# A change to a kernel

A Trainium2 kernel in raw Bass. Each change is traced through the code before it is run; then its result is given, and at the end why.

## The inputs

From the reference program:

~~~python
kernel_name = 'mk_vit_tower_postln_d1_tok_img256_r4_0518bb'
~~~

The reference program's inputs, by name, type and shape:

~~~text
x: float32 [16, 1, 1024, 64]
L0_tok_d_gamma_batched: float32 [1024, 1024]
L0_tok_Wq: float32 [64, 64]
L0_tok_bq: float32 [64]
L0_tok_Wk: float32 [64, 64]
L0_tok_bk: float32 [64]
L0_tok_Wv: float32 [64, 64]
L0_tok_bv: float32 [64]
L0_tok_Wo: float32 [64, 64]
L0_tok_bo: float32 [64]
L0_tok_prelu_a: float32 []
L0_attn_conv_w: float32 [64, 64, 5]
L0_attn_conv_b: float32 [64]
L0_attn_sqrt_beta: float32 [1, 1, 64]
L0_attn_ln_w: float32 [64]
L0_attn_ln_b: float32 [64]
L0_attn_q_w: float32 [64, 64]
L0_attn_q_b: float32 [64]
L0_attn_k_w: float32 [64, 64]
L0_attn_k_b: float32 [64]
L0_attn_v_w: float32 [64, 64]
L0_attn_v_b: float32 [64]
L0_attn_out_w: float32 [64, 64]
L0_attn_out_b: float32 [64]
L0_attn_gammas: float32 [8, 1, 1]
L0_ffn_router_w: float32 [32, 64]
L0_ffn_router_b: float32 [32]
L0_ffn_W1: float32 [32, 64, 16]
L0_ffn_b1: float32 [32, 16]
L0_ffn_W2: float32 [32, 16, 64]
L0_ffn_b2: float32 [32, 64]
~~~

## The kernel

This version passes the check below. Parts that the changes do not touch are left out, as marked.

~~~python
import math
from contextlib import ExitStack
import concourse.bass as bass
from concourse import mybir
ALU = mybir.AluOpType
ACT = mybir.ActivationFunctionType
AX = mybir.AxisListType
F32 = mybir.dt.float32
BF16 = mybir.dt.bfloat16
DS = bass.ds
P = 128
B, T, D = 16, 1024, 64
NB = T // P
H, DK = 8, 8
TAPS = 5
E, HID = 32, 16
KP = 96
NPART = 3
VW = DK + 1
G = 2
HP = H // G
NSTEP = B * HP
ORDER = (7, 0, 6, 1, 5, 2, 4, 3)
UNITS = [(g, qb) for g in range(G) for qb in ORDER]
NU = len(UNITS)
HEADW = sum(P * (qb + 1) for qb in range(NB))
OFF = [P * qb * (qb + 1) // 2 for qb in range(NB)]
LAG = 2
GROUPS = [(u, j, min(4, qb + 1 - j)) for u, (g, qb) in enumerate(UNITS) for j in range(0, qb + 1, 4)]
NG = len(GROUPS)
NQ = NU // 4
MASKED = -1e32
LN_FLOOR = math.log(1e-5)
def alone(eng, sem):
    eng.sem_inc(sem("passed"), 1)
def setup_phase(nc, a, st, hold):
    ident, identb, maskb, pos, gam = hold["ident"], hold["identb"], hold["maskb"], hold["pos"], hold["gam"]
    with ExitStack() as c:
        sb = lambda n, s, d=F32: c.enter_context(nc.sbuf_tensor(n, s, d))
        sem = lambda n: c.enter_context(nc.semaphore(n))
        maskf = sb("maskf", [P, P])
        e = sb("gam_exp", [P, 4, H])
        par = sb("par", [P, H, 2])
        loaded, ab, ex, ln, sp, stored, rc = (sem("set_" + n) for n in
                                              ("loaded", "abs", "exp", "ln", "sp", "stored", "rc"))
        conv = sem("set_conv")
        with nc.Block() as block:
            @block.sync
            def _(sp_):
                sp_.dma_start(ident[:], a["c_ident"]).then_inc(loaded, 16)
                sp_.dma_start(maskf[:], a["c_mask"]).then_inc(loaded, 16)
                sp_.dma_start(pos[:], a["c_pos"]).then_inc(loaded, 16)
                sp_.dma_start(gam[:], a["gammas"]).then_inc(loaded, 16)
                sp_.wait_ge(sp, 4)
                with sp_.Fori(0, B) as b:
                    for s in range(HP):
                        sp_.dma_start(st["par"][DS(b * HP + s, 1)].rearrange("a p g k -> (a p) g k"),
                                      par[:, s * G:(s + 1) * G, :]).then_inc(stored, 16)
                sp_.wait_ge(stored, 16 * NSTEP)
            @block.vector
            def _(dve):
# ... lines 62 to 68 left out
                dve.tensor_scalar(par[:, :, 0], e[:, 3], -1.0, None, ALU.mult).then_inc(sp, 1)
                dve.reciprocal(e[:, 0], e[:, 3]).then_inc(sp, 1)
                dve.wait_ge(sp, 3)
                dve.scalar_tensor_tensor(par[:, :, 1], e[:, 0], LN_FLOOR ** 2, e[:, 0], ALU.mult, ALU.mult).then_inc(sp, 1)
            @block.scalar
            def _(act):
                act.wait_ge(ab, 1)
                act.activation(e[:, 1], e[:, 0], ACT.Exp, scale=-1.0).then_inc(ex, 1)
                act.wait_ge(ex, 1)
                act.activation(e[:, 2], e[:, 1], ACT.Ln, bias=1.0).then_inc(ln, 1)
def token_phase(nc, a, st, hold):
    ident = hold["ident"]
    with ExitStack() as c:
        sb = lambda n, s, d=F32: c.enter_context(nc.sbuf_tensor(n, s, d))
        names = {}
        def sem(n):
            if n not in names:
                names[n] = c.enter_context(nc.semaphore("a_" + n))
            return names[n]
# ... lines 88 to 111 left out
        qk = sb("qk", [P, T])
# ... lines 113 to 115 left out
        p0, p1, p2, p3 = (c.enter_context(nc.psum_tensor(f"pa{i}", [P, T], F32)) for i in range(4))
# ... lines 117 to 141 left out
                            sp.dma_start(st["qk"][DS(b * D, D), w, r], part[w * D:(w + 1) * D, r, :]).then_inc(sem("qk_stored"), 16)
# ... lines 143 to 146 left out
            def _(pool):
                with pool.Fori(0, B) as b:
                    pool.wait_ge(sem("h1"), b + 1)
                    alone(pool, sem)
                    pool.tensor_copy(h1[:, :, 1, :], h1[:, :, 0, :]).then_inc(sem("h1_twice"), 1)
                    pool.wait_ge(sem("part0"), b + 1 + 1)
                    pool.tensor_tensor(rest[:], qk[:], part[:, 0, :], ALU.subtract).then_inc(sem("rest"), 1)
# ... lines 154 to 179 left out
                        dve.wait_ge(sem("scores"), NB * b + s + 1)
# ... lines 181 to 262 left out
                            last.then_inc(sem("scores"), 1)
# ... lines 264 to 302 left out
def attention_phase(nc, a, st, hold):
    ident, identb, maskb, pos = hold["ident"], hold["identb"], hold["maskb"], hold["pos"]
    with ExitStack() as c:
        sb = lambda n, s, d=F32: c.enter_context(nc.sbuf_tensor(n, s, d))
        names = {}
        def sem(n):
            if n not in names:
                names[n] = c.enter_context(nc.semaphore("b_" + n))
            return names[n]
        qs = [[sb(f"qs{p}{g}", [KP, T], BF16) for g in range(G)] for p in range(2)]
        ks = [[sb(f"ks{p}{g}", [KP, T], BF16) for g in range(G)] for p in range(2)]
        xe = [sb(f"xe{p}", [P, G, HEADW]) for p in range(2)]
        vals = [sb(f"vals{p}", [P, NB, G * VW]) for p in range(2)]
        par = [sb(f"par{p}", [P, G, 2]) for p in range(2)]
        NSC = 3
        behind = sb("behind", [P, NSC, T // 2 + 1])
        negmax = sb("negmax", [P, 2, NU])
        rtot = sb("rtot", [P, 2, NU])
        max2 = sb("max2", [P, 2, NU])
        pt = [sb(f"pt{i}", [P, 512]) for i in range(2)]
        ot = [sb(f"ot{i}", [P, 512]) for i in range(2)]
        o = sb("o", [P, G, NB, VW])
        s1 = [c.enter_context(nc.psum_tensor(f"s1_{i}", [P, T], F32)) for i in range(2)]
        s2 = c.enter_context(nc.psum_tensor("s2", [P, T], F32))
        tp = c.enter_context(nc.psum_tensor("tp", [P, 512], F32))
        op = c.enter_context(nc.psum_tensor("op", [P, 512], F32))
        POOL_ODD = lambda u: u % 2 == 0
        NODD = sum(not POOL_ODD(u) for u in range(NU))
        width = lambda u: P * (UNITS[u][1] + 1)
        def span(p, u, k0=0, k1=None):
            g, qb = UNITS[u]
            return xe[p][:, g, OFF[qb] + k0:OFF[qb] + (width(u) if k1 is None else k1)]
        def plane(p, u, odd):
            g, qb = UNITS[u]
            return xe[p][:, g, OFF[qb] + odd:OFF[qb] + width(u):2]
        def tail(u, shift):
            h = width(u) // 2
            return behind[:, u % NSC, T // 2 - h + shift:T // 2 + shift]
        def scores(pe, dst, p, u):
            g, qb = UNITS[u]
            w = width(u)
            q = qs[p][g][:, qb * P:(qb + 1) * P]
            for lo in range(0, w, 512):
                hi = min(lo + 512, w)
                pe.matmul(dst[:, lo:hi], q, ks[p][g][:, lo:hi], start=True, stop=hi < w)
            return pe.matmul(dst[:, w - P:w], identb[:], maskb[:], start=False, stop=True)
        def pe_front(pe, m, p, u, turn):
            g, qb = UNITS[u]
            if u % NB == 0:
                pe.wait_ge(sem(f"qk_loaded{g}{p}"), 32 * NPART * turn + 32 * NPART)
            if u >= 2 or not isinstance(m, int) or m > 0:
                pe.wait_ge(sem("exp1"), NU * m + u - 1)
            scores(pe, s1[u % 2], p, u).then_inc(sem("scores1"), 1)
        def pe_back_scores(pe, m, p, u):
            pe.wait_ge(sem("weighted"), NU * m + u + 1)
            scores(pe, s2, p, u).then_inc(sem("scores2"), 1)
        def pe_values(pe, m, p, k, turn):
            u, j0, n = GROUPS[k]
            g, qb = UNITS[u]
            pe.wait_ge(sem("exp2"), NG * m + k + 1)
            if k == 0:
                pe.wait_ge(sem(f"v_loaded{p}"), 32 * turn + 32)
            if j0 == 0 and u % 4 == 0:
                pe.wait_ge(sem("ot"), NQ * m + u // 4 + 1)
            for i in range(n):
                j = j0 + i
                last = pe.matmul(op[32 * i:32 * i + VW, (u % 4) * P:(u % 4 + 1) * P],
                                 vals[p][:, j, g * VW:(g + 1) * VW], pt[k % 2][:, i * P:(i + 1) * P],
                                 start=j0 == 0, stop=j + 4 > qb)
            last.then_inc(sem("products"), 1)
        def pe_back_products(pe, m, p, u, turn):
            for k, (gu, j0, n) in enumerate(GROUPS):
                if gu != u:
                    continue
                if j0 == 0:
                    pe.wait_ge(sem("shifted"), NU * m + u + 1)
                if k >= 1:
                    pe.wait_ge(sem("exp2"), NG * m + k)
                if j0 == 0 and (u == 0 or u % 4 == 2 and u > 4):
                    pe.wait_ge(sem("o"), NU * m + 4 * (u // 4) + 1)
                for i in range(n):
                    last = pe.transpose(tp[:, i * P:(i + 1) * P], span(p, u, (j0 + i) * P, (j0 + i + 1) * P), ident[:])
                last.then_inc(sem("transposed"), 1)
                if k >= 1:
                    pe_values(pe, m, p, k - 1, turn)
        def pe_out(pe, m, q):
            k = [i for i, (u, _, _) in enumerate(GROUPS) if u // 4 == q][-1]
            pe.wait_ge(sem("ot"), NQ * m + q + 1 + 1)
            done = [i for i, (u, _, _) in enumerate(GROUPS) if u <= min(4 * q + 5, NU - 1)][-1]
            pe.wait_ge(sem("exp2"), NG * m + done + 1)
            for i in range(4):
                last = pe.transpose(tp[:, i * P:(i + 1) * P], ot[q % 2][:, i * P:(i + 1) * P], ident[:])
            last.then_inc(sem("rows"), 1)
        def pe_step(pe, front, back, p, turn, bturn):
            for s in range(NU + LAG + 1):
                if back is not None and s - LAG >= 0 and s - LAG < NU:
                    u = s - LAG
                    pe_back_scores(pe, back, 1 - p, u)
                if front is not None and s < NU:
                    pe_front(pe, front, p, s, turn)
                u = s - LAG - 1
                if back is not None and 0 <= u < NU:
                    pe_back_products(pe, back, 1 - p, u, bturn)
                    if u % 4 == 1 and u > 4:
                        pe_out(pe, back, u // 4 - 1)
            if back is not None:
                pe_values(pe, back, 1 - p, NG - 1, bturn)
                pe_out(pe, back, NQ - 1)
        def act_step(act, front, back, p, turn, bturn):
            bp = 1 - p
            if back is not None:
                for g in range(G):
                    act.wait_ge(sem("clipped"), NU * back + NB * (g + 1))
                    act.activation(xe[bp][:, g, :], xe[bp][:, g, :], ACT.Sqrt).then_inc(sem("dist"), 1)
                for g in range(G):
                    act.wait_ge(sem("dist"), G * back + g + 1)
                    if g == 0:
                        act.wait_ge(sem(f"v_loaded{bp}"), 32 * bturn + 32)
                    act.activation(xe[bp][:, g, :], xe[bp][:, g, :], ACT.Exp, scale=par[bp][:, g, 0:1]).then_inc(sem("effect"), 1)
            for s in range(NU + LAG + 1):
                if front is not None and s < NU:
                    act.wait_ge(sem("negmax"), NU * front + s + 1)
                    act.activation(span(p, s), s1[s % 2][:, 0:width(s)], ACT.Exp, bias=negmax[:, p, s:s + 1]).then_inc(sem("exp1"), 1)
                u = s - LAG - 1
                if back is not None and 0 <= u < NU:
                    for k, (gu, j0, n) in enumerate(GROUPS):
                        if gu != u:
                            continue
                        act.wait_ge(sem("transposed"), NG * back + k + 1)
                        if k >= 2:
                            act.wait_ge(sem("products"), NG * back + k - 1)
                        act.activation(pt[k % 2][:, 0:n * P], tp[:, 0:n * P], ACT.Exp, scale=-1.0).then_inc(sem("exp2"), 1)
        def dve_out(dve, m, q):
            dve.wait_ge(sem("rows"), NQ * m + q + 1)
            if q == 0:
                dve.wait_ge(sem("o_stored"), 16 * m + 1)
            for i in range(4):
                g, qb = UNITS[4 * q + i]
                dve.tensor_reduce(o[:, g, qb, :], tp[:, i * P:(i + 1) * P].rearrange("p (j d) -> p d j", d=32)[:, 0:VW, 0:min(4, qb + 1)],
                                  AX.X, ALU.add).then_inc(sem("o"), 1)
        def dve_ot(dve, m, q):
            k = [i for i, (u, _, _) in enumerate(GROUPS) if u // 4 == q][-1]
            dve.wait_ge(sem("products"), NG * m + k + 1)
            dve.tensor_copy(ot[q % 2][:], op[:]).then_inc(sem("ot"), 1)
        def dve_step(dve, front, back, p, turn, bturn):
            bp = 1 - p
            for s in range(NU + LAG + 3):
                if front is not None and s < NU:
                    dve.wait_ge(sem("scores1"), NU * front + s + 1)
                    dve.tensor_reduce(negmax[:, p, s:s + 1], s1[s % 2][:, 0:width(s)], AX.X, ALU.max, negate=True).then_inc(sem("negmax"), 1)
                u = s - LAG
                if back is not None and 0 <= u < NU:
                    dve.wait_ge(sem("scores2"), NU * back + u + 1)
                    if u % NB == 0:
                        dve.wait_ge(sem("effect"), G * back + UNITS[u][0] + 1)
                    alone(dve, sem)
                    dve.tensor_tensor_reduce(out=span(bp, u), in0=span(bp, u), in1=s2[:, 0:width(u)], scale=1.0, scalar=-3.4e38,
                                             op0=ALU.mult, op1=ALU.max, accum_out=max2[:, bp, u:u + 1]).then_inc(sem("weighted"), 1)
                u = s - 1
                if front is not None and 0 <= u < NU:
                    w = width(u)
                    g, qb = UNITS[u]
                    dve.wait_ge(sem("exp1"), NU * front + u + 1)
                    x = xe[p][:, g, :]
                    hi = OFF[qb] + w - 1
                    lo = OFF[qb] - 1
                    odd = x[:, hi:lo if lo >= 0 else None:-2]
                    even = x[:, hi - 1:lo if lo >= 0 else None:-2]
                    t = tail(u, 0)[:, ::-1]
                    dve.tensor_tensor_scan(t, odd, even, 0.0, ALU.add, ALU.add).then_inc(sem("scan"), 1)
                    dve.wait_ge(sem("scan"), NU * front + u + 1)
                    dve.reciprocal(rtot[:, p, u:u + 1], tail(u, 0)[:, 0:1]).then_inc(sem("rtot"), 1)
                u = s - 2
                if front is not None and 0 <= u < NU:
                    w = width(u)
                    if not POOL_ODD(u):
                        dve.wait_ge(sem("added"), NU * front + u + 1)
                        dve.tensor_tensor(plane(p, u, 1), tail(u, 1), pos[:, T - w + 1:T:2], ALU.mult).then_inc(sem("far_odd"), 1)
                    if u == 0:
                        dve.wait_ge(sem(f"v_loaded{p}"), 32 * turn + 32)
                    dve.wait_ge(sem("rtot"), NU * front + u + 1)
                    if not POOL_ODD(u):
                        dve.wait_ge(sem("far_odd"), NODD * front + sum(not POOL_ODD(v) for v in range(u + 1)))
                    dve.wait_ge(sem("far"), NU * front + u + 1)
                    dve.tensor_scalar(span(p, u), span(p, u), rtot[:, p, u:u + 1], par[p][:, UNITS[u][0], 1:2],
                                      ALU.mult, ALU.min).then_inc(sem("clipped"), 1)
                u = s - LAG - 1
                if back is not None and 0 <= u < NU:
                    if u % 4 == 0 and u > 0:
                        dve_ot(dve, back, u // 4 - 1)
                    if u % 4 == 1 and u > 4:
                        dve_out(dve, back, u // 4 - 1)
            if back is not None:
                dve_ot(dve, back, NQ - 1)
                dve_out(dve, back, NQ - 1)
        def pool_step(pool, front, back, p, turn, bturn):
            bp = 1 - p
            for s in range(NU + LAG + 3):
                u = s - 1
                if front is not None and 0 <= u < NU:
                    pool.wait_ge(sem("scan"), NU * front + u + 1)
                    pool.tensor_tensor(plane(p, u, 0), tail(u, 1), plane(p, u, 1), ALU.add).then_inc(sem("added"), 1)
                    w = width(u)
                    pool.wait_ge(sem("added"), NU * front + u + 1)
                    if POOL_ODD(u):
                        pool.tensor_tensor(plane(p, u, 1), tail(u, 1), pos[:, T - w + 1:T:2], ALU.mult)
                    pool.tensor_tensor(plane(p, u, 0), plane(p, u, 0), pos[:, T - w:T:2], ALU.mult).then_inc(sem("far"), 1)
                u = s - LAG
                if back is not None and 0 <= u < NU:
                    pool.wait_ge(sem("weighted"), NU * back + u + 1 + 1)
                    alone(pool, sem)
                    pool.tensor_scalar(span(bp, u), span(bp, u), -1.0, max2[:, bp, u:u + 1], ALU.mult, ALU.add).then_inc(sem("shifted"), 1)
        def loads(sp, m, p, first=False):
            for g in range(G):
                if not first:
                    sp.wait_ge(sem("scores2"), m * NU - 2 * NU + NB * (g + 1))
                head = st["qk"][DS((m * G + g) * DK, DK)].rearrange("d w r t -> w r d t")
                for r in range(NPART):
                    to = slice(r * NPART * DK, (r + 1) * NPART * DK)
                    sp.dma_start(qs[p][g][to, :], head[0, r].unsqueeze(0).to_broadcast([NPART, DK, T])).then_inc(sem(f"qk_loaded{g}{p}"), 16)
                    sp.dma_start(ks[p][g][to, :], head[1]).then_inc(sem(f"qk_loaded{g}{p}"), 16)
            if not first:
                sp.wait_ge(sem("products"), m * NG - NG)
            sp.dma_start(vals[p][:], st["v"][DS(m, 1)].rearrange("a p n w -> (a p) n w")).then_inc(sem(f"v_loaded{p}"), 16)
            sp.dma_start(par[p][:], st["par"][DS(m, 1)].rearrange("a p g k -> (a p) g k")).then_inc(sem(f"v_loaded{p}"), 16)
        def store(sp, m):
            sp.wait_ge(sem("o"), NU * m + NU + 1)
            sp.dma_start(st["o"][DS(m, 1)].rearrange("a p w -> (a p) w"), o[:].rearrange("p g n d -> p (g n d)")).then_inc(sem("o_stored"), 16)
        def steps(eng, step):
            step(eng, 0, None, 0, 0, None)
            with eng.Fori(0, (NSTEP - 2) // 2) as i:
                step(eng, i * 2 + 1, i * 2, 1, i, i)
                step(eng, i * 2 + 2, i * 2 + 1, 0, i + 1, i)
            step(eng, NSTEP - 1, NSTEP - 2, 1, NSTEP // 2 - 1, NSTEP // 2 - 1)
            step(eng, None, NSTEP - 1, 0, None, NSTEP // 2 - 1)
        with nc.Block() as block:
            @block.sync
            def _(sp):
                sp.sem_inc(sem("o_stored"), 1)
                sp.wait_ge(sem("pads"), 4 * G)
                loads(sp, 0, 0, first=True)
                loads(sp, 1, 1, first=True)
                with sp.Fori(0, (NSTEP - 2) // 2) as i:
                    loads(sp, i * 2 + 2, 0)
                    store(sp, i * 2)
                    loads(sp, i * 2 + 3, 1)
                    store(sp, i * 2 + 1)
                store(sp, NSTEP - 2)
                store(sp, NSTEP - 1)
                sp.wait_ge(sem("o_stored"), 16 * NSTEP + 1)
            @block.gpsimd
            def _(pool):
                steps(pool, pool_step)
            @block.vector
            def _(dve):
                for p in range(2):
                    for g in range(G):
                        dve.memset(qs[p][g][D:KP, :], 0.0).then_inc(sem("pads"), 1)
                        dve.memset(ks[p][g][D:KP, :], 0.0).then_inc(sem("pads"), 1)
                dve.memset(op[:], 0.0).then_inc(sem("cleared"), 1)
                dve.memset(behind[:, :, T // 2:T // 2 + 1], 0.0).then_inc(sem("cleared"), 1)
                dve.sem_inc(sem("weighted"), 1)
                dve.sem_inc(sem("ot"), 1)
                dve.sem_inc(sem("o"), 1)
                steps(dve, dve_step)
            @block.scalar
            def _(act):
                steps(act, act_step)
            @block.tensor
            def _(pe):
                pe.wait_ge(sem("cleared"), 2)
                steps(pe, pe_step)
def channel_phase(nc, a, st, hold, out):
    ident = hold["ident"]
    with ExitStack() as c:
        sb = lambda n, s, d=F32: c.enter_context(nc.sbuf_tensor(n, s, d))
        names = {}
        def sem(n):
            if n not in names:
                names[n] = c.enter_context(nc.semaphore("c_" + n))
            return names[n]
        NC = E * HID // P
# ... lines 585 to 611 left out
        q0, q1, q2, q3 = (c.enter_context(nc.psum_tensor(f"pc{i}", [P, T], F32)) for i in range(4))
        half = lambda t, i: t[:, i * 512:(i + 1) * 512]
        blk = lambda t, i, w=P: t[:, i * w:(i + 1) * w]
        rows = lambda t: t.rearrange("p (n d) -> p n d", d=D)
# ... lines 616 to 636 left out
                sp.sem_inc(sem("stored"), 1)
# ... lines 638 to 644 left out
                    sp.dma_start(out[DS(b, 1)].rearrange("a (n p) d -> (a p) n d", p=P), y[:]).then_inc(sem("stored"), 16)
                sp.wait_ge(sem("stored"), 16 * B + 1)
# ... lines 647 to 694 left out
                    dve.wait_ge(sem("stored"), 16 * b + 1)
# ... lines 696 to 774 left out
def program(nc, a, out):
    st = {
        "par": nc.dram_tensor("step_par", [NSTEP, P, G, 2], F32).ap(),
        "h1": nc.dram_tensor("tok_rows", [B, P, NB, D], F32).ap(),
        "v": nc.dram_tensor("value_rows", [NSTEP, P, NB, G * VW], F32).ap(),
        "qk": nc.dram_tensor("qk_parts", [B * H * DK, 2, NPART, T], BF16).ap(),
        "o": nc.dram_tensor("attended_rows", [NSTEP, P, G * NB * VW], F32).ap(),
    }
    with ExitStack() as c:
        hold = {
            "ident": c.enter_context(nc.sbuf_tensor("ident", [P, P], F32)),
            "identb": c.enter_context(nc.sbuf_tensor("identb", [P, P], BF16)),
            "maskb": c.enter_context(nc.sbuf_tensor("maskb", [P, P], BF16)),
            "pos": c.enter_context(nc.sbuf_tensor("pos", [P, T], F32)),
            "gam": c.enter_context(nc.sbuf_tensor("gam", [P, H], F32)),
# ... lines 790 to 794 left out
def kernel(**inputs):
# ... lines 796 to 813 left out
    arrays = {
# ... lines 815 to 818 left out
        "bo_row": padded(KP, np.tile(tok["bo"], NB)),
        "cb_row": padded(KP, np.tile(att["conv_b"], NB)),
# ... lines 821 to 844 left out
    a = {n: nc.dram_tensor("in_" + n, x.shape, mybir.dt.from_np(x.dtype), kind="ExternalInput").ap() for n, x in arrays.items()}
    out = nc.dram_tensor("out_rows", (B, T, D), F32, kind="ExternalOutput").ap()
# ... lines 847 to 850 left out
~~~

## The check

Each version is built for the chip and then run in the instruction-level simulator with its race detector on. The run must end, and the outputs must be finite and agree with the reference within bounds. A version can fail by a data race, a semaphore race, a deadlock, NaN or inf, wrong values, a read of memory that it has not written, or a refusal by the build. The simulator fills memory that was never written with NaN and refuses most reads of bytes that still belong to an earlier tile.

## Change 1, to the kernel above

~~~diff
--- before.py
+++ after.py
@@ -1,4 +1,5 @@
 import math
+from collections import namedtuple
 from contextlib import ExitStack
 import concourse.bass as bass
 from concourse import mybir
@@ -24,13 +25,31 @@
 UNITS = [(g, qb) for g in range(G) for qb in ORDER]
 NU = len(UNITS)
 HEADW = sum(P * (qb + 1) for qb in range(NB))
-OFF = [P * qb * (qb + 1) // 2 for qb in range(NB)]
-LAG = 2
-GROUPS = [(u, j, min(4, qb + 1 - j)) for u, (g, qb) in enumerate(UNITS) for j in range(0, qb + 1, 4)]
-NG = len(GROUPS)
+WIDTH = [P * (qb + 1) for g, qb in UNITS]
+START = [sum(WIDTH[:u]) for u in range(NU)]
+TILES = [(u, j, min(4, qb + 1 - j)) for u, (g, qb) in enumerate(UNITS) for j in range(0, qb + 1, 4)]
+NT = len(TILES)
 NQ = NU // 4
+SCAN, CLIP = 1, 2
+SQRT_SLOT = 4
+EFFECT = NU + SQRT_SLOT
+WEIGH = EFFECT + 2
+SUM = WEIGH + 1
+NBEHIND = 4
 MASKED = -1e32
 LN_FLOOR = math.log(1e-5)
+Group = namedtuple("Group", "n p turn")
+def POOL_ODD(u):
+    return u % 2 == 0
+NODD = sum(not POOL_ODD(u) for u in range(NU))
+def first(m):
+    return isinstance(m.n, int) and m.n == 0
+def last(m):
+    return isinstance(m.n, int) and m.n == NSTEP - 1
+def tiles_of(u):
+    return [k for k, tile in enumerate(TILES) if tile[0] == u]
+def head(t, g):
+    return t[:, g * HEADW:(g + 1) * HEADW]
 def alone(eng, sem):
     eng.sem_inc(sem("passed"), 1)
 def setup_phase(nc, a, st, hold):
@@ -40,7 +59,7 @@
         sem = lambda n: c.enter_context(nc.semaphore(n))
         maskf = sb("maskf", [P, P])
         e = sb("gam_exp", [P, 4, H])
-        par = sb("par", [P, H, 2])
+        par = sb("par", [P, 2, H])
         loaded, ab, ex, ln, sp, stored, rc = (sem("set_" + n) for n in
                                               ("loaded", "abs", "exp", "ln", "sp", "stored", "rc"))
         conv = sem("set_conv")
@@ -54,9 +73,10 @@
                 sp_.wait_ge(sp, 4)
                 with sp_.Fori(0, B) as b:
                     for s in range(HP):
-                        sp_.dma_start(st["par"][DS(b * HP + s, 1)].rearrange("a p g k -> (a p) g k"),
-                                      par[:, s * G:(s + 1) * G, :]).then_inc(stored, 16)
-                sp_.wait_ge(stored, 16 * NSTEP)
+                        for k in range(2):
+                            sp_.dma_start(st["par"][DS(b * HP + s, 1), k].rearrange("a p g -> (a p) g"),
+                                          par[:, k, s * G:(s + 1) * G]).then_inc(stored, 16)
+                sp_.wait_ge(stored, 16 * 2 * NSTEP)
             @block.vector
             def _(dve):
                 dve.wait_ge(loaded, 64)
@@ -66,10 +86,10 @@
                 dve.wait_ge(ln, 1)
                 dve.scalar_tensor_tensor(e[:, 3], gam[:], 0.0, e[:, 2], ALU.max, ALU.add).then_inc(sp, 1)
                 dve.wait_ge(sp, 1)
-                dve.tensor_scalar(par[:, :, 0], e[:, 3], -1.0, None, ALU.mult).then_inc(sp, 1)
+                dve.tensor_scalar(par[:, 0], e[:, 3], -1.0, None, ALU.mult).then_inc(sp, 1)
                 dve.reciprocal(e[:, 0], e[:, 3]).then_inc(sp, 1)
                 dve.wait_ge(sp, 3)
-                dve.scalar_tensor_tensor(par[:, :, 1], e[:, 0], LN_FLOOR ** 2, e[:, 0], ALU.mult, ALU.mult).then_inc(sp, 1)
+                dve.scalar_tensor_tensor(par[:, 1], e[:, 0], LN_FLOOR ** 2, e[:, 0], ALU.mult, ALU.mult).then_inc(sp, 1)
             @block.scalar
             def _(act):
                 act.wait_ge(ab, 1)
@@ -311,14 +331,12 @@
             return names[n]
         qs = [[sb(f"qs{p}{g}", [KP, T], BF16) for g in range(G)] for p in range(2)]
         ks = [[sb(f"ks{p}{g}", [KP, T], BF16) for g in range(G)] for p in range(2)]
-        xe = [sb(f"xe{p}", [P, G, HEADW]) for p in range(2)]
+        xe = [sb(f"xe{p}", [P, G * HEADW]) for p in range(2)]
         vals = [sb(f"vals{p}", [P, NB, G * VW]) for p in range(2)]
-        par = [sb(f"par{p}", [P, G, 2]) for p in range(2)]
-        NSC = 3
-        behind = sb("behind", [P, NSC, T // 2 + 1])
-        negmax = sb("negmax", [P, 2, NU])
-        rtot = sb("rtot", [P, 2, NU])
-        max2 = sb("max2", [P, 2, NU])
+        limit = [sb(f"limit{p}", [P, G]) for p in range(2)]
+        rate = [sb(f"rate{p}", [P, G]) for p in range(2)]
+        negmax, rtot, max2 = sb("negmax", [P, 2, NU]), sb("rtot", [P, 2, NU]), sb("max2", [P, 2, NU])
+        behind = sb("behind", [P, NBEHIND, T // 2 + 1])
         pt = [sb(f"pt{i}", [P, 512]) for i in range(2)]
         ot = [sb(f"ot{i}", [P, 512]) for i in range(2)]
         o = sb("o", [P, G, NB, VW])
@@ -326,229 +344,242 @@
         s2 = c.enter_context(nc.psum_tensor("s2", [P, T], F32))
         tp = c.enter_context(nc.psum_tensor("tp", [P, 512], F32))
         op = c.enter_context(nc.psum_tensor("op", [P, 512], F32))
-        POOL_ODD = lambda u: u % 2 == 0
-        NODD = sum(not POOL_ODD(u) for u in range(NU))
-        width = lambda u: P * (UNITS[u][1] + 1)
-        def span(p, u, k0=0, k1=None):
+        def group(i, c):
+            if isinstance(i, int) and not 0 <= 2 * i + c < NSTEP:
+                return None
+            return Group(i * 2 + c, c % 2, i + c // 2)
+        def at(i, c, s, delay):
+            d, u = divmod(s - delay, NU)
+            return group(i, c + d), u
+        def span(m, u, k0=0, k1=None):
+            return xe[m.p][:, START[u] + k0:START[u] + (WIDTH[u] if k1 is None else k1)]
+        def plane(m, u, odd):
+            return xe[m.p][:, START[u] + odd:START[u] + WIDTH[u]:2]
+        def tail(u, shift):
+            h = WIDTH[u] // 2
+            return behind[:, u % NBEHIND, T // 2 - h + shift:T // 2 + shift]
+        def scores(pe, dst, m, u):
             g, qb = UNITS[u]
-            return xe[p][:, g, OFF[qb] + k0:OFF[qb] + (width(u) if k1 is None else k1)]
-        def plane(p, u, odd):
-            g, qb = UNITS[u]
-            return xe[p][:, g, OFF[qb] + odd:OFF[qb] + width(u):2]
-        def tail(u, shift):
-            h = width(u) // 2
-            return behind[:, u % NSC, T // 2 - h + shift:T // 2 + shift]
-        def scores(pe, dst, p, u):
-            g, qb = UNITS[u]
-            w = width(u)
-            q = qs[p][g][:, qb * P:(qb + 1) * P]
+            w = WIDTH[u]
+            q = qs[m.p][g][:, qb * P:(qb + 1) * P]
             for lo in range(0, w, 512):
                 hi = min(lo + 512, w)
-                pe.matmul(dst[:, lo:hi], q, ks[p][g][:, lo:hi], start=True, stop=hi < w)
+                pe.matmul(dst[:, lo:hi], q, ks[m.p][g][:, lo:hi], start=True, stop=hi < w)
             return pe.matmul(dst[:, w - P:w], identb[:], maskb[:], start=False, stop=True)
-        def pe_front(pe, m, p, u, turn):
+        def pe_front(pe, m, u):
+            if u % NB == 0:
+                pe.wait_ge(sem(f"qk_loaded{UNITS[u][0]}{m.p}"), m.turn * 32 * NPART + 32 * NPART)
+            if not first(m) or u >= 2:
+                pe.wait_ge(sem("exp1"), m.n * NU + u - 1)
+            scores(pe, s1[u % 2], m, u).then_inc(sem("scores1"), 1)
+        def pe_back(pe, m, u):
+            pe.wait_ge(sem("weighted"), m.n * NU + u + 1)
+            scores(pe, s2, m, u).then_inc(sem("scores2"), 1)
+        def pe_values(pe, m, k):
+            u, j0, n = TILES[k]
             g, qb = UNITS[u]
-            if u % NB == 0:
-                pe.wait_ge(sem(f"qk_loaded{g}{p}"), 32 * NPART * turn + 32 * NPART)
-            if u >= 2 or not isinstance(m, int) or m > 0:
-                pe.wait_ge(sem("exp1"), NU * m + u - 1)
-            scores(pe, s1[u % 2], p, u).then_inc(sem("scores1"), 1)
-        def pe_back_scores(pe, m, p, u):
-            pe.wait_ge(sem("weighted"), NU * m + u + 1)
-            scores(pe, s2, p, u).then_inc(sem("scores2"), 1)
-        def pe_values(pe, m, p, k, turn):
-            u, j0, n = GROUPS[k]
-            g, qb = UNITS[u]
-            pe.wait_ge(sem("exp2"), NG * m + k + 1)
+            pe.wait_ge(sem("exp2"), m.n * NT + k + 1)
             if k == 0:
-                pe.wait_ge(sem(f"v_loaded{p}"), 32 * turn + 32)
+                pe.wait_ge(sem(f"v_loaded{m.p}"), m.turn * 16 + 16)
             if j0 == 0 and u % 4 == 0:
-                pe.wait_ge(sem("ot"), NQ * m + u // 4 + 1)
+                pe.wait_ge(sem("ot"), m.n * NQ + u // 4 + 1)
             for i in range(n):
                 j = j0 + i
                 last = pe.matmul(op[32 * i:32 * i + VW, (u % 4) * P:(u % 4 + 1) * P],
-                                 vals[p][:, j, g * VW:(g + 1) * VW], pt[k % 2][:, i * P:(i + 1) * P],
+                                 vals[m.p][:, j, g * VW:(g + 1) * VW], pt[k % 2][:, i * P:(i + 1) * P],
                                  start=j0 == 0, stop=j + 4 > qb)
             last.then_inc(sem("products"), 1)
-        def pe_back_products(pe, m, p, u, turn):
-            for k, (gu, j0, n) in enumerate(GROUPS):
-                if gu != u:
-                    continue
-                if j0 == 0:
-                    pe.wait_ge(sem("shifted"), NU * m + u + 1)
-                if k >= 1:
-                    pe.wait_ge(sem("exp2"), NG * m + k)
-                if j0 == 0 and (u == 0 or u % 4 == 2 and u > 4):
-                    pe.wait_ge(sem("o"), NU * m + 4 * (u // 4) + 1)
+        def pe_transposes(pe, m, before, u):
+            pe.wait_ge(sem("shifted"), m.n * NU + u + 1)
+            if u % 4 == 2 and (u > 2 or not first(m)):
+                pe.wait_ge(sem("o"), m.n * NU + 4 * (u // 4) + 1)
+            for k in tiles_of(u):
+                _, j0, n = TILES[k]
+                if not first(m) or k > 0:
+                    pe.wait_ge(sem("exp2"), m.n * NT + k)
                 for i in range(n):
-                    last = pe.transpose(tp[:, i * P:(i + 1) * P], span(p, u, (j0 + i) * P, (j0 + i + 1) * P), ident[:])
+                    last = pe.transpose(tp[:, i * P:(i + 1) * P], span(m, u, (j0 + i) * P, (j0 + i + 1) * P), ident[:])
                 last.then_inc(sem("transposed"), 1)
-                if k >= 1:
-                    pe_values(pe, m, p, k - 1, turn)
-        def pe_out(pe, m, q):
-            k = [i for i, (u, _, _) in enumerate(GROUPS) if u // 4 == q][-1]
-            pe.wait_ge(sem("ot"), NQ * m + q + 1 + 1)
-            done = [i for i, (u, _, _) in enumerate(GROUPS) if u <= min(4 * q + 5, NU - 1)][-1]
-            pe.wait_ge(sem("exp2"), NG * m + done + 1)
+                if k > 0:
+                    pe_values(pe, m, k - 1)
+                elif before is not None:
+                    pe_values(pe, before, NT - 1)
+        def pe_rows(pe, m, q, read):
+            pe.wait_ge(sem("ot"), m.n * NQ + q + 1 + 1)
+            pe.wait_ge(sem("exp2"), m.n * NT + read)
             for i in range(4):
                 last = pe.transpose(tp[:, i * P:(i + 1) * P], ot[q % 2][:, i * P:(i + 1) * P], ident[:])
             last.then_inc(sem("rows"), 1)
-        def pe_step(pe, front, back, p, turn, bturn):
-            for s in range(NU + LAG + 1):
-                if back is not None and s - LAG >= 0 and s - LAG < NU:
-                    u = s - LAG
-                    pe_back_scores(pe, back, 1 - p, u)
-                if front is not None and s < NU:
-                    pe_front(pe, front, p, s, turn)
-                u = s - LAG - 1
-                if back is not None and 0 <= u < NU:
-                    pe_back_products(pe, back, 1 - p, u, bturn)
-                    if u % 4 == 1 and u > 4:
-                        pe_out(pe, back, u // 4 - 1)
-            if back is not None:
-                pe_values(pe, back, 1 - p, NG - 1, bturn)
-                pe_out(pe, back, NQ - 1)
-        def act_step(act, front, back, p, turn, bturn):
-            bp = 1 - p
-            if back is not None:
-                for g in range(G):
-                    act.wait_ge(sem("clipped"), NU * back + NB * (g + 1))
-                    act.activation(xe[bp][:, g, :], xe[bp][:, g, :], ACT.Sqrt).then_inc(sem("dist"), 1)
-                for g in range(G):
-                    act.wait_ge(sem("dist"), G * back + g + 1)
-                    if g == 0:
-                        act.wait_ge(sem(f"v_loaded{bp}"), 32 * bturn + 32)
-                    act.activation(xe[bp][:, g, :], xe[bp][:, g, :], ACT.Exp, scale=par[bp][:, g, 0:1]).then_inc(sem("effect"), 1)
-            for s in range(NU + LAG + 1):
-                if front is not None and s < NU:
-                    act.wait_ge(sem("negmax"), NU * front + s + 1)
-                    act.activation(span(p, s), s1[s % 2][:, 0:width(s)], ACT.Exp, bias=negmax[:, p, s:s + 1]).then_inc(sem("exp1"), 1)
-                u = s - LAG - 1
-                if back is not None and 0 <= u < NU:
-                    for k, (gu, j0, n) in enumerate(GROUPS):
-                        if gu != u:
-                            continue
-                        act.wait_ge(sem("transposed"), NG * back + k + 1)
-                        if k >= 2:
-                            act.wait_ge(sem("products"), NG * back + k - 1)
+        def pe_step(pe, i, c):
+            for s in range(NU):
+                m, u = at(i, c, s, 0)
+                if m:
+                    pe_front(pe, m, u)
+                m, u = at(i, c, s, WEIGH)
+                if m:
+                    pe_back(pe, m, u)
+                m, u = at(i, c, s, SUM)
+                before, _ = at(i, c, s, SUM + NU)
+                if m:
+                    pe_transposes(pe, m, before, u)
+                    if u % 4 == 1 and u > 1:
+                        pe_rows(pe, m, u // 4 - 1, tiles_of(u)[-1] + 1)
+                    elif u == 1 and before:
+                        pe_rows(pe, before, NQ - 1, NT + tiles_of(u)[-1] + 1)
+                elif before and last(before) and u == 0:
+                    pe_values(pe, before, NT - 1)
+                    pe_rows(pe, before, NQ - 1, NT)
+        def act_step(act, i, c):
+            for s in range(NU):
+                if s == SQRT_SLOT and group(i, c - 1):
+                    m = group(i, c - 1)
+                    for g in range(G):
+                        act.wait_ge(sem("clipped"), m.n * NU + NB * (g + 1))
+                        act.activation(head(xe[m.p], g), head(xe[m.p], g), ACT.Sqrt).then_inc(sem("dist"), 1)
+                m, u = at(i, c, s, EFFECT)
+                if m and u % 2 == 0:
+                    g = u // NB
+                    act.wait_ge(sem("dist"), m.n * G + g + 1)
+                    if u == 0:
+                        act.wait_ge(sem(f"rate_loaded{m.p}"), m.turn * 16 + 16)
+                    two = xe[m.p][:, START[u]:START[u + 1] + WIDTH[u + 1]]
+                    act.activation(two, two, ACT.Exp, scale=rate[m.p][:, g:g + 1]).then_inc(sem("effect"), 1)
+                m, u = at(i, c, s, 0)
+                if m:
+                    act.wait_ge(sem("negmax"), m.n * NU + u + 1)
+                    act.activation(span(m, u), s1[u % 2][:, 0:WIDTH[u]], ACT.Exp,
+                                   bias=negmax[:, m.p, u:u + 1]).then_inc(sem("exp1"), 1)
+                m, u = at(i, c, s, SUM)
+                if m:
+                    for k in tiles_of(u):
+                        n = TILES[k][2]
+                        act.wait_ge(sem("transposed"), m.n * NT + k + 1)
+                        if not first(m) or k >= 2:
+                            act.wait_ge(sem("products"), m.n * NT + k - 1)
                         act.activation(pt[k % 2][:, 0:n * P], tp[:, 0:n * P], ACT.Exp, scale=-1.0).then_inc(sem("exp2"), 1)
-        def dve_out(dve, m, q):
-            dve.wait_ge(sem("rows"), NQ * m + q + 1)
+        def dve_copy_products(dve, m, q):
+            dve.wait_ge(sem("products"), m.n * NT + tiles_of(4 * q + 3)[-1] + 1)
+            dve.tensor_copy(ot[q % 2][:], op[:]).then_inc(sem("ot"), 1)
+        def dve_rows(dve, m, q):
+            dve.wait_ge(sem("rows"), m.n * NQ + q + 1)
             if q == 0:
-                dve.wait_ge(sem("o_stored"), 16 * m + 1)
+                dve.wait_ge(sem("o_stored"), m.n * 16 + 1)
             for i in range(4):
                 g, qb = UNITS[4 * q + i]
                 dve.tensor_reduce(o[:, g, qb, :], tp[:, i * P:(i + 1) * P].rearrange("p (j d) -> p d j", d=32)[:, 0:VW, 0:min(4, qb + 1)],
                                   AX.X, ALU.add).then_inc(sem("o"), 1)
-        def dve_ot(dve, m, q):
-            k = [i for i, (u, _, _) in enumerate(GROUPS) if u // 4 == q][-1]
-            dve.wait_ge(sem("products"), NG * m + k + 1)
-            dve.tensor_copy(ot[q % 2][:], op[:]).then_inc(sem("ot"), 1)
-        def dve_step(dve, front, back, p, turn, bturn):
-            bp = 1 - p
-            for s in range(NU + LAG + 3):
-                if front is not None and s < NU:
-                    dve.wait_ge(sem("scores1"), NU * front + s + 1)
-                    dve.tensor_reduce(negmax[:, p, s:s + 1], s1[s % 2][:, 0:width(s)], AX.X, ALU.max, negate=True).then_inc(sem("negmax"), 1)
-                u = s - LAG
-                if back is not None and 0 <= u < NU:
-                    dve.wait_ge(sem("scores2"), NU * back + u + 1)
-                    if u % NB == 0:
-                        dve.wait_ge(sem("effect"), G * back + UNITS[u][0] + 1)
+        def dve_step(dve, i, c):
+            for s in range(NU):
+                m, u = at(i, c, s, 0)
+                if m:
+                    dve.wait_ge(sem("scores1"), m.n * NU + u + 1)
+                    dve.tensor_reduce(negmax[:, m.p, u:u + 1], s1[u % 2][:, 0:WIDTH[u]], AX.X, ALU.max,
+                                      negate=True).then_inc(sem("negmax"), 1)
+                m, u = at(i, c, s, WEIGH)
+                if m:
+                    dve.wait_ge(sem("effect"), m.n * (NU // 2) + u // 2 + 1)
+                    dve.wait_ge(sem("scores2"), m.n * NU + u + 1)
                     alone(dve, sem)
-                    dve.tensor_tensor_reduce(out=span(bp, u), in0=span(bp, u), in1=s2[:, 0:width(u)], scale=1.0, scalar=-3.4e38,
-                                             op0=ALU.mult, op1=ALU.max, accum_out=max2[:, bp, u:u + 1]).then_inc(sem("weighted"), 1)
-                u = s - 1
-                if front is not None and 0 <= u < NU:
-                    w = width(u)
-                    g, qb = UNITS[u]
-                    dve.wait_ge(sem("exp1"), NU * front + u + 1)
-                    x = xe[p][:, g, :]
-                    hi = OFF[qb] + w - 1
-                    lo = OFF[qb] - 1
-                    odd = x[:, hi:lo if lo >= 0 else None:-2]
-                    even = x[:, hi - 1:lo if lo >= 0 else None:-2]
-                    t = tail(u, 0)[:, ::-1]
-                    dve.tensor_tensor_scan(t, odd, even, 0.0, ALU.add, ALU.add).then_inc(sem("scan"), 1)
-                    dve.wait_ge(sem("scan"), NU * front + u + 1)
-                    dve.reciprocal(rtot[:, p, u:u + 1], tail(u, 0)[:, 0:1]).then_inc(sem("rtot"), 1)
-                u = s - 2
-                if front is not None and 0 <= u < NU:
-                    w = width(u)
+                    dve.tensor_tensor_reduce(out=span(m, u), in0=span(m, u), in1=s2[:, 0:WIDTH[u]], scale=1.0, scalar=-3.4e38,
+                                             op0=ALU.mult, op1=ALU.max, accum_out=max2[:, m.p, u:u + 1]).then_inc(sem("weighted"), 1)
+                scanned, u = at(i, c, s, SCAN)
+                if scanned:
+                    dve.wait_ge(sem("exp1"), scanned.n * NU + u + 1)
+                    dve.tensor_tensor_scan(tail(u, 0)[:, ::-1], plane(scanned, u, 1)[:, ::-1], plane(scanned, u, 0)[:, ::-1],
+                                           0.0, ALU.add, ALU.add).then_inc(sem("scan"), 1)
+                m, u = at(i, c, s, CLIP)
+                if m:
                     if not POOL_ODD(u):
-                        dve.wait_ge(sem("added"), NU * front + u + 1)
-                        dve.tensor_tensor(plane(p, u, 1), tail(u, 1), pos[:, T - w + 1:T:2], ALU.mult).then_inc(sem("far_odd"), 1)
+                        dve.wait_ge(sem("added"), m.n * NU + u + 1)
+                        dve.tensor_tensor(plane(m, u, 1), tail(u, 1), pos[:, T - WIDTH[u] + 1:T:2], ALU.mult).then_inc(sem("far_odd"), 1)
                     if u == 0:
-                        dve.wait_ge(sem(f"v_loaded{p}"), 32 * turn + 32)
-                    dve.wait_ge(sem("rtot"), NU * front + u + 1)
+                        dve.wait_ge(sem(f"limit_loaded{m.p}"), m.turn * 16 + 16)
+                    dve.wait_ge(sem("rtot"), m.n * NU + u + 1)
                     if not POOL_ODD(u):
-                        dve.wait_ge(sem("far_odd"), NODD * front + sum(not POOL_ODD(v) for v in range(u + 1)))
-                    dve.wait_ge(sem("far"), NU * front + u + 1)
-                    dve.tensor_scalar(span(p, u), span(p, u), rtot[:, p, u:u + 1], par[p][:, UNITS[u][0], 1:2],
+                        dve.wait_ge(sem("far_odd"), m.n * NODD + sum(not POOL_ODD(v) for v in range(u + 1)))
+                    dve.wait_ge(sem("far"), m.n * NU + u + 1)
+                    dve.tensor_scalar(span(m, u), span(m, u), rtot[:, m.p, u:u + 1], limit[m.p][:, UNITS[u][0]:UNITS[u][0] + 1],
                                       ALU.mult, ALU.min).then_inc(sem("clipped"), 1)
-                u = s - LAG - 1
-                if back is not None and 0 <= u < NU:
-                    if u % 4 == 0 and u > 0:
-                        dve_ot(dve, back, u // 4 - 1)
-                    if u % 4 == 1 and u > 4:
-                        dve_out(dve, back, u // 4 - 1)
-            if back is not None:
-                dve_ot(dve, back, NQ - 1)
-                dve_out(dve, back, NQ - 1)
-        def pool_step(pool, front, back, p, turn, bturn):
-            bp = 1 - p
-            for s in range(NU + LAG + 3):
-                u = s - 1
-                if front is not None and 0 <= u < NU:
-                    pool.wait_ge(sem("scan"), NU * front + u + 1)
-                    pool.tensor_tensor(plane(p, u, 0), tail(u, 1), plane(p, u, 1), ALU.add).then_inc(sem("added"), 1)
-                    w = width(u)
-                    pool.wait_ge(sem("added"), NU * front + u + 1)
+                if scanned:
+                    u = (s - SCAN) % NU
+                    dve.wait_ge(sem("scan"), scanned.n * NU + u + 1)
+                    dve.reciprocal(rtot[:, scanned.p, u:u + 1], tail(u, 0)[:, 0:1]).then_inc(sem("rtot"), 1)
+                m, u = at(i, c, s, SUM + 1)
+                before, _ = at(i, c, s, SUM + 1 + NU)
+                if u == 0 and before:
+                    dve_copy_products(dve, before, NQ - 1)
+                elif u % 4 == 0 and u > 0 and m:
+                    dve_copy_products(dve, m, u // 4 - 1)
+                if u == 1 and before:
+                    dve_rows(dve, before, NQ - 1)
+                elif u % 4 == 1 and u > 1 and m:
+                    dve_rows(dve, m, u // 4 - 1)
+        def pool_step(pool, i, c):
+            for s in range(NU):
+                m, u = at(i, c, s, WEIGH)
+                if m:
+                    pool.wait_ge(sem("weighted"), m.n * NU + u + 1 + 1)
+                    alone(pool, sem)
+                    pool.tensor_scalar(span(m, u), span(m, u), -1.0, max2[:, m.p, u:u + 1], ALU.mult, ALU.add).then_inc(sem("shifted"), 1)
+                m, u = at(i, c, s, SCAN)
+                if m:
+                    pool.wait_ge(sem("scan"), m.n * NU + u + 1)
+                    pool.tensor_tensor(plane(m, u, 0), tail(u, 1), plane(m, u, 1), ALU.add).then_inc(sem("added"), 1)
+                    pool.wait_ge(sem("added"), m.n * NU + u + 1)
                     if POOL_ODD(u):
-                        pool.tensor_tensor(plane(p, u, 1), tail(u, 1), pos[:, T - w + 1:T:2], ALU.mult)
-                    pool.tensor_tensor(plane(p, u, 0), plane(p, u, 0), pos[:, T - w:T:2], ALU.mult).then_inc(sem("far"), 1)
-                u = s - LAG
-                if back is not None and 0 <= u < NU:
-                    pool.wait_ge(sem("weighted"), NU * back + u + 1 + 1)
-                    alone(pool, sem)
-                    pool.tensor_scalar(span(bp, u), span(bp, u), -1.0, max2[:, bp, u:u + 1], ALU.mult, ALU.add).then_inc(sem("shifted"), 1)
-        def loads(sp, m, p, first=False):
-            for g in range(G):
-                if not first:
-                    sp.wait_ge(sem("scores2"), m * NU - 2 * NU + NB * (g + 1))
-                head = st["qk"][DS((m * G + g) * DK, DK)].rearrange("d w r t -> w r d t")
-                for r in range(NPART):
-                    to = slice(r * NPART * DK, (r + 1) * NPART * DK)
-                    sp.dma_start(qs[p][g][to, :], head[0, r].unsqueeze(0).to_broadcast([NPART, DK, T])).then_inc(sem(f"qk_loaded{g}{p}"), 16)
-                    sp.dma_start(ks[p][g][to, :], head[1]).then_inc(sem(f"qk_loaded{g}{p}"), 16)
-            if not first:
-                sp.wait_ge(sem("products"), m * NG - NG)
-            sp.dma_start(vals[p][:], st["v"][DS(m, 1)].rearrange("a p n w -> (a p) n w")).then_inc(sem(f"v_loaded{p}"), 16)
-            sp.dma_start(par[p][:], st["par"][DS(m, 1)].rearrange("a p g k -> (a p) g k")).then_inc(sem(f"v_loaded{p}"), 16)
-        def store(sp, m):
-            sp.wait_ge(sem("o"), NU * m + NU + 1)
-            sp.dma_start(st["o"][DS(m, 1)].rearrange("a p w -> (a p) w"), o[:].rearrange("p g n d -> p (g n d)")).then_inc(sem("o_stored"), 16)
+                        pool.tensor_tensor(plane(m, u, 1), tail(u, 1), pos[:, T - WIDTH[u] + 1:T:2], ALU.mult)
+                    pool.tensor_tensor(plane(m, u, 0), plane(m, u, 0), pos[:, T - WIDTH[u]:T:2], ALU.mult).then_inc(sem("far"), 1)
+        def load_qk(sp, m, g):
+            heads = st["qk"][DS((m.n * G + g) * DK, DK)].rearrange("d w r t -> w r d t")
+            for r in range(NPART):
+                to = slice(r * NPART * DK, (r + 1) * NPART * DK)
+                sp.dma_start(qs[m.p][g][to, :], heads[0, r].unsqueeze(0).to_broadcast([NPART, DK, T])).then_inc(sem(f"qk_loaded{g}{m.p}"), 16)
+                sp.dma_start(ks[m.p][g][to, :], heads[1]).then_inc(sem(f"qk_loaded{g}{m.p}"), 16)
+        def load_limit(sp, m):
+            sp.dma_start(limit[m.p][:], st["par"][DS(m.n, 1), 1].rearrange("a p g -> (a p) g")).then_inc(sem(f"limit_loaded{m.p}"), 16)
+        def load_rate(sp, m):
+            sp.dma_start(rate[m.p][:], st["par"][DS(m.n, 1), 0].rearrange("a p g -> (a p) g")).then_inc(sem(f"rate_loaded{m.p}"), 16)
+        def load_values(sp, m):
+            sp.dma_start(vals[m.p][:], st["v"][DS(m.n, 1)].rearrange("a p n w -> (a p) n w")).then_inc(sem(f"v_loaded{m.p}"), 16)
+        def sp_step(sp, i, c):
+            old, before, m, following = (group(i, c + d) for d in (-2, -1, 0, 1))
+            if following and before:
+                sp.wait_ge(sem("clipped"), before.n * NU + NU)
+                load_limit(sp, following)
+            if old and m:
+                sp.wait_ge(sem("scores2"), old.n * NU + NU)
+                load_qk(sp, m, 1)
+                sp.wait_ge(sem("effect"), old.n * (NU // 2) + NU // 2)
+                load_rate(sp, m)
+                sp.wait_ge(sem("products"), old.n * NT + NT)
+                load_values(sp, m)
+            if old:
+                sp.wait_ge(sem("o"), old.n * NU + NU + 1)
+                sp.dma_start(st["o"][DS(old.n, 1)].rearrange("a p w -> (a p) w"), o[:].rearrange("p g n d -> p (g n d)")).then_inc(sem("o_stored"), 16)
+            if following and before:
+                sp.wait_ge(sem("scores2"), before.n * NU + NB)
+                load_qk(sp, following, 0)
         def steps(eng, step):
-            step(eng, 0, None, 0, 0, None)
-            with eng.Fori(0, (NSTEP - 2) // 2) as i:
-                step(eng, i * 2 + 1, i * 2, 1, i, i)
-                step(eng, i * 2 + 2, i * 2 + 1, 0, i + 1, i)
-            step(eng, NSTEP - 1, NSTEP - 2, 1, NSTEP // 2 - 1, NSTEP // 2 - 1)
-            step(eng, None, NSTEP - 1, 0, None, NSTEP // 2 - 1)
+            step(eng, 0, 0)
+            step(eng, 0, 1)
+            with eng.Fori(0, (NSTEP - 4) // 2) as i:
+                step(eng, i, 2)
+                step(eng, i, 3)
+            for m in range(NSTEP - 2, NSTEP + 2):
+                step(eng, m // 2, m % 2)
         with nc.Block() as block:
             @block.sync
             def _(sp):
                 sp.sem_inc(sem("o_stored"), 1)
                 sp.wait_ge(sem("pads"), 4 * G)
-                loads(sp, 0, 0, first=True)
-                loads(sp, 1, 1, first=True)
-                with sp.Fori(0, (NSTEP - 2) // 2) as i:
-                    loads(sp, i * 2 + 2, 0)
-                    store(sp, i * 2)
-                    loads(sp, i * 2 + 3, 1)
-                    store(sp, i * 2 + 1)
-                store(sp, NSTEP - 2)
-                store(sp, NSTEP - 1)
+                for n in range(2):
+                    m = group(0, n)
+                    for g in range(G):
+                        load_qk(sp, m, g)
+                    load_limit(sp, m)
+                    load_rate(sp, m)
+                    load_values(sp, m)
+                steps(sp, sp_step)
                 sp.wait_ge(sem("o_stored"), 16 * NSTEP + 1)
             @block.gpsimd
             def _(pool):
@@ -774,7 +805,7 @@
     return slice(n * P, (n + 1) * P)
 def program(nc, a, out):
     st = {
-        "par": nc.dram_tensor("step_par", [NSTEP, P, G, 2], F32).ap(),
+        "par": nc.dram_tensor("step_par", [NSTEP, 2, P, G], F32).ap(),
         "h1": nc.dram_tensor("tok_rows", [B, P, NB, D], F32).ap(),
         "v": nc.dram_tensor("value_rows", [NSTEP, P, NB, G * VW], F32).ap(),
         "qk": nc.dram_tensor("qk_parts", [B * H * DK, 2, NPART, T], BF16).ap(),
~~~

### Trace

1. Hunks in order.
   - Constants: `OFF`, `LAG` and `GROUPS` go. `WIDTH`, `START`, `TILES`, `SQRT_SLOT = 4`, `EFFECT`, `WEIGH`, `SUM` and `NBEHIND = 4` arrive, with the `Group` tuple and its helpers.
   - `setup_phase`: `par` becomes [P, 2, H], with two stores per step and a `stored` wait of 16 * 2 * NSTEP.
   - `attention_phase` buffers: `xe` is flat, `limit`/`rate` replace `par`, and `behind` has four slots.
   - PE, ACT, DVE and Pool bodies are rebuilt around `at(i, c, s, delay)`, and the SP body around `group(i, c + d)`. They touch `s1`, `s2`, `tp`, `op`, `pt`, `ot` and `o`, and semaphores `exp1`, `exp2`, `ot`, `o`, `rows`, `products`, `effect`, `clipped`, `limit_loaded`, `rate_loaded` and `v_loaded`.
   - `steps`: two unrolled steps, a loop over c = 2, 3, then steps 62 to 65.
   - `program`: `step_par` becomes [NSTEP, 2, P, G].

2. Numbers. B = 16 and HP = 4 give NSTEP = 64. NU = 16, NQ = 4. Blocks 0 to 3 have one tile and 4 to 7 have two, so each g has 12 and NT = 24. EFFECT = 20, WEIGH = 22, SUM = 23. The loop has 30 trips and covers steps 2 to 61; steps 62 to 65 follow. The last group's final values fall at delay 39, step 65 slot 7, inside the range.

3. Space and operands. `behind` gains one slot of 513 fp32, 2052 bytes per partition, while `xe` keeps 2 * 9216 fp32. The attention buffers total far below 208 KiB. PSUM stays at 2 + 2 + 2 + 1 + 1 = 8 banks. Pool touches only `xe`, `behind`, `pos` and `max2`, all SBUF, as the Trainium skill's PSUM page requires of GpSimd.

4. Setup stores: are both halves of the new DRAM layout written? For k = 0 and 1, 2 * NSTEP stores of 16 reach 2048, the value awaited. `load_limit` reads index 1, written from `par[:, 1]`; `load_rate` reads index 0, holding the negated rate. The names and indices agree.

5. Can `behind` be overwritten too early? The scan of u runs in slot u + 1, and slot `u % 4` is reused at slot u + 5. In slot u + 2 DVE has waited for `rtot`, `far` and, for odd u, `far_odd`, which covers every reader. NU is a multiple of 4, so the rotation continues across groups.

6. Can `xe[p]` be overwritten by group m + 2? ACT writes unit u at relative slot 32 + u, having waited for `transposed` of the same unit at slot 23 + u. The same `START[u]` range is used by both, so this reuse is ordered.

7. Are `effect` counts right? `two` covers units u and u + 1, which are contiguous by `START`. Eight increments come per group, and DVE waits for `m.n * 8 + u // 2 + 1`. Unit 0 needs 1 and unit 15 needs 8. Sqrt of both heads precedes in slot 20 and waits for `clipped` 16, which DVE reaches in slot 17.

8. `pt` and `tp` across groups. Tile 0 of the next group writes `pt[0]` after `products` n * 24 - 1, so tile 22 is done; tile 1 waits for tile 23. NT is even, so parity holds. For `tp`, the `o` wait at u = 6 is n * 16 + 5: the initial 1 plus four reductions. At u = 2 it is n * 16 + 1, the whole previous group. Those waits cover the rows.

9. `first` and `last` with a loop value. In the loop's first trip c = 2 can name group 0 symbolically, but at SUM only for units 9 to 15, where the special cases do not apply. The `before` of slots 0 to 6 may be group -1; it is used only for u = 0 or u = 1, which fall at slots 7 and 8. No bad index comes from this.

10. PE against DVE around `op`. PE runs `m, u = at(i, c, s, SUM)`, so group 0 unit 4 is at slot 27, step 1 slot 11. `ORDER[4]` is 5, so unit 4 has two tiles with j0 = 0 and 4. Units 0 to 3 (blocks 7, 0, 6, 1) have 2 + 1 + 2 + 1 = 6 tiles, so unit 4 owns k = 6 and 7. PE issues transposes 6, values 5, transposes 7, values 6. Values 6 has `j0 == 0 and u % 4 == 0` and waits for `ot` at 0 + 1 + 1 = 2.

11. Where is `ot` brought to 2? The start gives `dve.sem_inc(sem("ot"), 1)`. The next increment is `dve_copy_products(dve, m, 0)`, called with `at(i, c, s, SUM + 1)` at u = 4, therefore slot 28, step 1 slot 12. Its own `products` wait is tile 5 + 1 = 6, which PE already supplied in slot 27.

12. Can DVE get to that copy while PE stands at values 6? DVE's slot 28 begins with the front of group 1 unit 12: `dve.wait_ge(sem("scores1"), m.n * NU + u + 1)`, which is 16 + 12 + 1 = 29. PE does `pe_front` first in each slot, so up to slot 27 it has issued 16 + 12 = 28 increments. The 29th is in PE slot 28, behind the blocked values 6. DVE waits on `scores1` 29 and PE waits on `ot` 2. Nobody else increments either semaphore.

13. Could another path release it? The engine streams take their waits in program order, and the copy comes after the front, weigh, scan and clip code of the same slot. ACT in slot 27 may finish tile 7, since `transposed` 8 is issued before values 6 and `products` 6 is met. That leads no further: ACT's slot 28 front needs `negmax` 29 from DVE. Pool in slot 28 needs DVE as well. The old code placed the copy at `s - LAG - 1`, the same slot as PE's transposes of that unit, where the front scores had already been issued; the new delay is one slot later. So the cycle closes.

14. Does the first group escape earlier? Values 0 of group 0, slot 23, asks `ot` 1, which the initial increment gives. Slots 24 to 26 ask nothing of `ot`. The first `rows` is in slot 28 on PE. So step 1 slot 11 is the first stop.

15. SP beforehand: in step 1, `clipped` 16 and `scores2` 8 are required, but the latter needs only slots to 29 and guards `qs[0][0]` properly. Its waits add no earlier fault.

16. Weighing: buffer reuse, counts and indices traced above are ordered. The PE/DVE cycle on `ot` and `scores1` depends on no timing and arrives in step 1, before any output of the attention phase is stored. Forecast: the kernel hangs there, with PE at `ot` 2 and DVE at `scores1` 29.

Verdict before the run: it deadlocks (chance of passing: 3 in 100).

### Result

The version deadlocked.

~~~text
DeadlockException: Deadlock detected!
simulate(): machine quiescent with 35 timeline(s) still parked — deadlock:
  core 0 I-1069: parked on SemWait { wait: SyncWait { sync_type: semaphore, id: 166, ant_name: Some("b_weighted"), wait_mode: sem_ge_imm, wait_value: Some(8), wait_reg: None }, receive_overhead_ns: 8 }
  core 0 I-2100: parked on SemWait { wait: SyncWait { sync_type: semaphore, id: 171, ant_name: Some("b_scores1"), wait_mode: sem_ge_imm, wait_value: Some(29), wait_reg: None }, receive_overhead_ns: 7 }
  core 0 I-3701: parked on SemWait { wait: SyncWait { sync_type: semaphore, id: 172, ant_name: Some("b_negmax"), wait_mode: sem_ge_imm, wait_value: Some(29), wait_reg: None }, receive_overhead_ns: 8 }
  core 0 I-4768: parked on SemWait { wait: SyncWait { sync_type: semaphore, id: 170, ant_name: Some("b_ot"), wait_mode: sem_ge_imm, wait_value: Some(2), wait_reg: None }, receive_overhead_ns: 29 }
[cut]
~~~

## Trying a fix

Steps 10 to 13 already found this fault. PE I-4768 parks at `b_ot` 2 before values of tile 6; DVE I-2100 parks at `b_scores1` 29. ACT's `b_negmax` 29 and Pool's `b_weighted` 8 follow. The copy must run at delay `SUM`, also for `before`.

~~~diff
--- before.py
+++ after.py
@@ -505,10 +505,12 @@
                     dve.wait_ge(sem("scan"), scanned.n * NU + u + 1)
                     dve.reciprocal(rtot[:, scanned.p, u:u + 1], tail(u, 0)[:, 0:1]).then_inc(sem("rtot"), 1)
-                m, u = at(i, c, s, SUM + 1)
-                before, _ = at(i, c, s, SUM + 1 + NU)
+                m, u = at(i, c, s, SUM)
+                before, _ = at(i, c, s, SUM + NU)
                 if u == 0 and before:
                     dve_copy_products(dve, before, NQ - 1)
                 elif u % 4 == 0 and u > 0 and m:
                     dve_copy_products(dve, m, u // 4 - 1)
+                m, u = at(i, c, s, SUM + 1)
+                before, _ = at(i, c, s, SUM + 1 + NU)
                 if u == 1 and before:
                     dve_rows(dve, before, NQ - 1)
~~~

In slot 27 PE issues its front scores and values 5 before it needs `ot` 2, so DVE can reach the copy and supply it. The same holds at u = 0 for the previous group. Rows stay one slot later, where PE's `o` wait follows that slot's scores. No count or space changes. The risk is a race or a group-boundary fault in later steps that the early deadlock hid; the traced waits show none. Chance of passing: 86 in 100.

The patched version passed the check.

The run confirms that moving the copy to `SUM` and `SUM + NU` ends the deadlock, and it shows no further fault behind it; the patched version was not run on a chip. The patch cures the cycle and keeps the rest of the change. It gives up only the slot of delay between PE's transposes and DVE's copy. Which of the two delays would have failed alone is not tested. The rows rightly stay at `SUM + 1`.

## Why change 1 failed

The deciding rule comes from the code: each stream meets its waits in written order, so an increment must not stand behind a wait that only the blocked stream can feed, and only after the wait at which it is blocked. Before the change, `dve_ot` ran in the slot of PE's transposes, after scores already issued. A chip would hang too (not run), since the Trainium skill's page on debugging hangs names unsatisfiable semaphore waits as a cause.

The trace in hindsight. The forecast was right, and steps 10 to 12 decided it. Step 13's reading of ACT and Pool is borne out by the message: Pool's `b_weighted` 8 is the wait for unit 6, in slot 28. Step 14's claim of the first stop agrees with the parked values. The pass of the patched version fits the finding of steps 5 to 8 that the reuse of buffers is ordered.

To carry over. When a software pipeline is rewritten with per-stage slot delays, check for each cross-engine wait that the stream supplying the increment does not first meet a wait that the blocked stream feeds only after its own blocked wait, in a later slot or later in the same one; a delay one slot larger on the copy was enough here.
